# A change to a kernel

A Trainium2 kernel in raw Bass. Each change is traced through the code before it is run; then its result is given, and at the end why.

## The inputs

From the reference program:

~~~python
kernel_name = 'mk_vit_tower_d1_tok_img768_r4_a660a4'
~~~

The reference program's inputs, by name, type and shape:

~~~text
x: float32 [64, 3, 96, 96]
L0_tok_W: float32 [768, 192]
L0_attn_W_attn: float32 [576, 192]
L0_attn_b_attn: float32 [576]
L0_attn_W_o: float32 [192, 192]
L0_attn_b_o: float32 [192]
L0_ffn_router_w: float32 [8, 192]
L0_ffn_w1: float32 [8, 192, 768]
L0_ffn_b1: float32 [8, 768]
L0_ffn_w2: float32 [8, 768, 192]
L0_ffn_b2: float32 [8, 192]
~~~

## The kernel

This version passes the check below. Parts that the changes do not touch are left out, as marked.

~~~python
from contextlib import ExitStack
import numpy as np
import concourse.bass as bass
from concourse import mybir
F32 = mybir.dt.float32
F16 = mybir.dt.float16
BF16 = mybir.dt.bfloat16
U32 = mybir.dt.uint32
ALU = mybir.AluOpType
ACT = mybir.ActivationFunctionType
AX = mybir.AxisListType
B, CIN, IMG, PATCH = 64, 3, 96, 16
SIDE = IMG // PATCH
T = SIDE * SIDE
C, HEADS = 192, 12
HD = C // HEADS
E, F = 8, 768
DTOK = CIN * PATCH * PATCH
KT = DTOK // 128
TI = 3
TT = TI * T
NT = -(-B // TI)
HC = C // 2
HCP = 112
HH = HEADS // 2
GH = 3
NG = HEADS // GH
KEYS = GH * T
GC = GH * HD
VD = HD + 1
VG = NG * VD
WQKV = 2 * C + GH * VG
FC = F // 128
LAST = B * T - (NT - 1) * TT
# ... lines 35 to 43 stand in the diff
EPS = 1e-5
# ... lines 45 to 60 stand in the diff
        def sb(name, shape, dt=F32):
            return ctx.enter_context(nc.sbuf_tensor(name, shape, dt))
        def sem(name):
            return ctx.enter_context(nc.semaphore(name))
        H = sb("H", [TT, NT * C])
        XRING, VRING, XSLOTS, WSLOTS = 4, 4, 8, 3
# ... lines 67 to 75 left out
        ONE = sb("ONE", [1, 128], F16)
        IDF = sb("IDF", [128, 128])
        IDH = sb("IDH", [128, 128], F16)
# ... lines 79 to 81 left out
        EID = sb("EID", [TT, E])
        WA = [sb(f"WA{p}", [HC + 1, 2 * WQKV], F16) for p in "hl"]
        WO = [sb(f"WO{p}", [HC + 1, 2 * C], F16) for p in "hl"]
        WR = [sb(f"WR{p}", [HC, 2 * E], F16) for p in "hl"]
        WSTG = sb("WSTG", [128, WSLOTS * F])
        XW = KT * TT
        REG = sb("REG", [128, max(6 * XW, NT * ROW)])
# ... lines 89 to 91 left out
        RB = REG[0:TT, 0:NT * ROW]
# ... lines 93 to 95 left out
        KB = KBR[0:HC, 0:KROW].bitcast(F16)
        WT = [W2[0][:, E * W2E - (2 - p) * KT * C:E * W2E - (1 - p) * KT * C] for p in range(2)]
        cut = [0]
# ... lines 99 to 119 stand in the diff
        SMALL = [(wtok, WT, 128, KT * C), (wqkv, WA, HC + 1, 2 * WQKV), (wo, WO, HC + 1, 2 * C), (wr, WR, HC, 2 * E)]
        RAW, LANDED, at = [], [], E * W2E
        for src, _, rows, cols in SMALL:
            raw = W2[1][:, at - 2 * cols:at].bitcast(F32)
            RAW.append(raw[0:rows, :])
            LANDED.append(raw[0:src.shape[0], :])
# ... lines 126 to 131 stand in the diff
                            (1, W2[1][0:LAST, 6 * 4 * C:7 * 4 * C].bitcast(F32))):
            BATCHES.append((at, tiles, home))
            at += tiles
        XF = [sb(f"XF{n}", [TT, 2 * C]) for n in (1, 2)]
        XP = sb("XP", [TT, 2 * 2 * C], F16)
        QM = [sb(f"QM{p}", [HC, 2 * 2 * DW], F16) for p in "hl"]
        VP = sb("VP", [TT, VRING * GH * 2 * VG], F16)
        VB = sb("VB", [KEYS, VRING * TI * GH * 2 * VG], F16)
        LG = sb("LG", [TT, NT * E])
        MX = sb("MX", [TT, 2 * HEADS])
        PR = sb("PR", [TT, 2 * HEADS * T])
        RD = sb("RD", [TT, 2 * HEADS])
        YF = sb("YF", [TT, 2 * C])
# ... lines 145 to 158 stand in the diff
            return (v.bitcast(dt) if dt != F32 else v)[:, 0:cols]
        const_in, consts_set = sem("const_in"), sem("consts_set")
        raw_in = [sem(f"raw_in{n}") for n in range(4)]
        small_hi, small_lo = sem("small_hi"), sem("small_lo")
        x_in = [sem(f"x_in{n}") for n in range(XSLOTS)]
        xh_done, xl_done, emb_mm, h_done = [sem(n) for n in ("xh_done", "xl_done", "emb_mm", "h_done")]
        st_done, st2_done, mv_done, ln_done, rs_done = [sem(n) for n in ("st_done", "st2_done", "mv_done", "ln_done", "rs_done")]
        n1_row, n1_hi, n1_lo, n1_mm, n1_done = [sem(f"norm1_{n}") for n in ("row", "hi", "lo", "mm", "done")]
        n2_row, n2_hi, n2_lo, n2_mm, n2_done = [sem(f"norm2_{n}") for n in ("row", "hi", "lo", "mm", "done")]
        qk_mm, v_mm = sem("qk_mm"), sem("v_mm")
        qh_done, kh_done, vh_done = sem("qh_done"), sem("kh_done"), sem("vh_done")
        ql_done, kl_done, vl_done = sem("ql_done"), sem("kl_done"), sem("vl_done")
        v_in = [sem(f"v_in{n}") for n in range(2)]
        s_mm, mx_done, sub_done, p_done = sem("s_mm"), sem("mx_done"), sem("sub_done"), sem("p_done")
        pt_mm, pth_done, ptl_done = sem("pt_mm"), sem("pth_done"), sem("ptl_done")
        o_mm, rd_done, yf_done, yh_done, yl_done = [sem(n) for n in ("o_mm", "rd_done", "yf_done", "yh_done", "yl_done")]
        yt_mm, yt_done, op_mm, h2_done = [sem(n) for n in ("yt_mm", "yt_done", "op_mm", "h2_done")]
        r_mm, lg_done, mi_done = sem("r_mm"), sem("lg_done"), sem("mi_done")
        route, gap_exp = sem("route"), sem("gap_exp")
# ... lines 178 to 195 stand in the diff
        def xhl(u, p):
            return XHL[:, (2 * u + p) * XW:(2 * u + p + 1) * XW]
        def htile(t):
            return H[:, ds(t * C, C)]
# ... lines 200 to 226 left out
        PROJ, ROUT = 208, 448
# ... lines 228 to 254 left out
        def _(sp):
# ... lines 256 to 266 left out
            def weights(n):
# ... lines 268 to 272 left out
                else:
                    half = W2E // 2
                    sp.dma_start(WSTG[:, slot:slot + half], w2[:, at * half:(at + 1) * half]).then_inc(w_in[n % WSLOTS], 16)
            sp.dma_start(LANDED[0], wtok).then_inc(raw_in[0], 16)
            for t in range(XSLOTS):
                patches(t)
            for n in range(1, len(SMALL)):
                sp.dma_start(LANDED[n], SMALL[n][0]).then_inc(raw_in[n], 16)
            for dst, src in CONSTS:
                sp.dma_start(dst[:, :], src).then_inc(const_in, 16)
            for t in range(XSLOTS, NT):
                sp.wait_ge(xl_done, t - XSLOTS + 1)
# ... lines 285 to 287 left out
            sp.wait_ge(consts_set, FILLS)
            for i in range(-2, NT + 1):
                for n in pieces(i - 1):
                    if n + WSLOTS < 2 * PIECES:
# ... lines 292 to 329 stand in the diff
                             H[0:home.shape[0], t * C:(t + tiles) * C].rearrange("p (t c) -> p t c", c=C)).then_inc(out_stored, 16)
            sp.wait_ge(out_stored, 16 * len(BATCHES))
        @block.gpsimd
        def _(gp):
            fills = [(EPSV[:, :], EPS / S_X ** 2), (ONE[:, :], S_G), (SCALE[:, :], S_W), (XN[HC:HC + 1, :], 0.0),
# ... lines 335 to 341 left out
            def norm1_row(t):
                need(gp, rs_done, 1 if t < FIRST_NORM else 2)
                need(gp, n1_lo, t - 1)
                nc.gpsimd.tensor_scalar(two(XF[0], t, C), htile(t), MEAN[:, t:t + 1], RS[:, t:t + 1],
                                        ALU.subtract, ALU.mult).then_inc(n1_row, 1)
# ... lines 347 to 358 left out
            def y_low(t):
                need(gp, yh_done, t + 1)
                yp = two(YP, t, 2 * C)
                nc.gpsimd.tensor_tensor(yp[:, C:2 * C], two(YF, t, C), yp[:, 0:C], ALU.subtract).then_inc(yl_done, 1)
# ... lines 363 to 373 left out
            gp.wait_ge(s_mm, NT)
            nc.gpsimd.memset(ONES, 1.0).then_inc(ones_set, 1)
            gp.wait_ge(ones_set, 1)
# ... lines 377 to 404 stand in the diff
            def patch_hi(t):
                act.wait_ge(x_in[t % XSLOTS], 16 * (t // XSLOTS + 1))
                need(act, emb_mm, t - 1)
                nc.scalar.activation(xhl(t % 2, 0), XS[t % XSLOTS], ACT.Copy, scale=S_X).then_inc(xh_done, 1)
            def h_out(t):
                act.wait_ge(emb_mm, t + 1)
                nc.scalar.activation(htile(t), bank(5 + t % 2, TT, C), ACT.Copy, scale=1 / S_XW).then_inc(h_done, 1)
# ... lines 412 to 470 left out
            def step(i):
                if has(i):
                    exps(i)
                for t in norm2_at(i - 1):
                    norm2_out(t)
                if has(i - 1):
                    y_hi(i - 1)
                if has(i + 2):
                    qk_hi(i + 2)
                if has(i + 3):
                    v_hi(i + 3)
                if group_end(i - 2):
                    inverse_deviation(group(i - 2))
                if has(i):
                    probs_hi(i)
                if has(i - 1):
                    y_out(i - 1)
                if has(i + 4):
                    norm1_out(i + 4)
                if has(i + 6):
                    norm1_hi(i + 6)
                for t in norm2_at(i):
                    norm2_hi(t)
                for n in pieces(i):
                    piece_hi(n)
# ... lines 496 to 499 left out
            for t in range(NT):
# ... lines 501 to 508 left out
                    act.wait_ge(consts_set, FILLS)
                if t in EMBEDDED:
                    step(EMBEDDED[t])
# ... lines 512 to 538 stand in the diff
                dve.wait_ge(small_hi, n + 1)
                low(SMALL[n][1][1][:, :], RAW[n], S_W, SMALL[n][1][0][:, :]).then_inc(small_lo, 1)
            def patch_lo(t):
# ... lines 542 to 546 left out
            def stats2(t):
                dve.wait_ge(h2_done, t + 1)
# ... lines 549 to 616 left out
            def step(i):
                if has(i):
                    shift(i)
                if has(i - 2):
                    residual(i - 2)
                if has(i - 1):
                    outputs(i - 1)
                if has(i - 2):
                    stats2(i - 2)
                    if group_end(i - 2):
                        variances(group(i - 2))
                for n in pieces(i - 1):
                    piece_lo(n)
                if has(i + 2):
                    qk_lo(i + 2)
                if has(i + 3):
                    v_lo(i + 3)
                for t in norm2_at(i - 1):
                    logits(t)
                if has(i):
                    probs_lo(i)
                if i == 0:
                    refine(1)
                if group_end(i - 2):
                    refine(group(i - 2))
# ... lines 642 to 660 left out
            variances(1)
            for i in range(NT + DRAIN):
                step(i)
# ... lines 664 to 706 stand in the diff
            dve.wait_ge(count, 1)
            nc.vector.tensor_scalar(CNTI, CNTI, 7, None, ALU.logical_shift_right).then_inc(count, 1)
            dve.wait_ge(count, 2)
            nc.vector.tensor_copy(CUM[0][:, E:2 * E], CNTI).then_inc(count, 1)
            for n, d in enumerate((1, 2, 4)):
                dve.wait_ge(count, 3 + n)
                a = CUM[n % 2]
                nc.vector.tensor_tensor(CUM[1 - n % 2][:, E:2 * E], a[:, E:2 * E], a[:, E - d:2 * E - d], ALU.add).then_inc(count, 1)
            dve.wait_ge(count, 6)
            cum = CUM[1]
            nc.vector.tensor_scalar(START, cum[:, E - 1:2 * E - 1], float(ST_), None, ALU.mult).then_inc(count, 1)
# ... lines 718 to 780 stand in the diff
                for k in range(TOPK):
                    if k:
                        dve.wait_ge(summed, 2 * n + 1)
                    h = H[0:home.shape[0], t * C:(t + tiles) * C].rearrange("p (t c) -> p t c", c=C)
# ... lines 785 to 792 stand in the diff
                n = 0
                for k in range(KT):
                    for a, b in PRODUCTS:
                        ins = nc.tensor.matmul(bank(5 + t % 2, TT, C), xhl(t % 2, a)[:, k * TT:(k + 1) * TT], WT[b][:, k * C:(k + 1) * C],
                                               start=n == 0, stop=n == 3 * KT - 1)
                        n += 1
                ins.then_inc(emb_mm, 1)
            def norm1_transpose(t):
# ... lines 801 to 805 left out
                for n in range(4):
                    ins = nc.tensor.transpose(bank(7, HC, 4 * TT, F16)[:, n * TT:(n + 1) * TT], xp[:, n * HC:(n + 1) * HC], IDH[0:TT, 0:TT])
                ins.then_inc(n1_mm, 1)
            def norm2_transpose(i, t):
# ... lines 810 to 813 left out
                for n in range(4):
                    ins = nc.tensor.transpose(bank(7, HC, 4 * TT, F16)[:, n * TT:(n + 1) * TT], rows2(t, n * HC, HC), IDH[0:TT, 0:TT])
                ins.then_inc(n2_mm, 1)
            def qk(t):
# ... lines 818 to 820 left out
                for j in range(4):
                    n = 0
                    for c in range(2):
                        for a, b in PRODUCTS:
                            ins = nc.tensor.matmul(bank(0, 128, 4 * TT)[:, j * TT:(j + 1) * TT],
# ... lines 826 to 828 left out
            def v(t):
# ... lines 830 to 832 left out
                for c in range(2):
                    for a, b in PRODUCTS:
                        ins = nc.tensor.matmul(bank(1, TT, GH * VG), xn(t, a, c), WA[b][:, c * WQKV + 2 * C:(c + 1) * WQKV], start=n == 0, stop=n == 5)
                        n += 1
                ins.then_inc(v_mm, 1)
            def scores(t):
# ... lines 839 to 843 left out
                for c in range(2):
                    for b in range(TI):
                        for p, q in PRODUCTS:
                            at = (2 * (t % 2) + c) * DW + b * TT
                            for r in range(3):
                                ins = nc.tensor.matmul(bank(2 + r, 128, 4 * T)[:, c * 2 * T:(c + 1) * 2 * T], QM[p][r * 32:(r + 1) * 32, at:at + 128],
# ... lines 850 to 876 left out
            def transpose_y(t):
# ... lines 878 to 882 left out
                for n in range(4):
                    ins = nc.tensor.transpose(bank(7, HC, 8 * TT, F16)[:, (4 + n) * TT:(5 + n) * TT], yp[:, n * HC:(n + 1) * HC], IDH[0:TT, 0:TT])
                ins.then_inc(yt_mm, 1)
            def project(t):
# ... lines 887 to 891 left out
                for c in range(2):
                    for a, b in PRODUCTS:
                        at = t % 2 * 4 * ST_ + (2 * a + c) * ST_
                        ins = nc.tensor.matmul(bank(6, TT, 512)[:, PROJ:PROJ + C], YT[:, at:at + TT], WO[b][:, c * C:(c + 1) * C], start=n == 0, stop=n == 5)
                        n += 1
                ins.then_inc(op_mm, 1)
            def router(i, t):
# ... lines 899 to 903 left out
                for c in range(2):
                    for a, b in PRODUCTS:
                        at = (2 * a + c) * TT
                        ins = nc.tensor.matmul(bank(6, TT, 512)[:, ROUT:ROUT + E], two(XT, t, 4 * TT)[:, at:at + TT], WR[b][:, c * E:(c + 1) * E],
# ... lines 908 to 910 left out
            def step(i):
                if has(i):
                    scores(i)
                if has(i - 2):
                    project(i - 2)
                if has(i - 1):
                    outputs(i - 1)
                for t in norm2_at(i - 1):
                    norm2_transpose(i, t)
                if has(i + 2):
                    qk(i + 2)
                if has(i + 3):
                    v(i + 3)
                for t in norm2_at(i - 1):
                    router(i, t)
                if has(i):
                    transpose_probs(i)
                if has(i + 4):
                    norm1_transpose(i + 4)
                if has(i - 1):
                    transpose_y(i - 1)
            pe.wait_ge(small_lo, 1)
            for t in range(NT):
# ... lines 934 to 936 left out
                    pe.wait_ge(small_lo, len(SMALL))
                    pe.wait_ge(consts_set, FILLS)
                if t in EMBEDDED:
# ... lines 940 to 960 stand in the diff
            def w2_at(e, f):
                if f == FC:
                    return [W2[p][0:1, ds(e * W2E + FC * C, C)] for p in range(2)]
                return [W2[p][:, ds(e * W2E + f * C, C)] for p in range(2)]
# ... lines 965 to 968 left out
                for ap in w1_at(e, f).values():
                    address(ap, LAST_COLUMN)
            def down_addresses(e, f):
# ... lines 972 to 979 stand in the diff
                    k = 0
                    for c in range(2):
                        for a, b in PRODUCTS:
                            at = u * 4 * ST_ + (2 * b + c) * ST_
                            ins = nc.tensor.matmul(bank(2 * u + f // (FC // 2), 128, FC // 2 * ST_)[:, w:w + ST_],
                                                   weights[a, c], YT[:, at:at + ST_], start=k == 0, stop=k == 5)
                            k += 1
                    if below is not None:
                        down_addresses(below, f)
                if below is not None:
# ... lines 990 to 997 stand in the diff
                        at = (u * FC + f) * ST_
                        nc.tensor.matmul(bank(4 + u, ST_, C), GP[a][:, at:at + ST_], weights[b],
                                         start=(f, a, b) == (0, 0, 0), stop=False)
                    if ahead is not None:
                        up_addresses(ahead, f)
                for p in range(2):
                    ins = nc.tensor.matmul(bank(4 + u, ST_, C), ONE[:, :], w2_at(e, FC)[p], start=False, stop=p == 1)
                ins.then_inc(down_mm, 1)
            def experts(s, n):
# ... lines 1007 to 1026 stand in the diff
                u = s % 2
                if s + 3 in range(LOADED, NS, LOADED):
                    load_experts(s + 3)
# ... lines 1030 to 1036 stand in the diff
    import concourse.bacc as bacc
    from concourse.bass_utils import run_bass_kernel_spmd
    def arr(name):
        return np.asarray(inputs[name])
# ... lines 1041 to 1061 left out
    tok = np.arange(TT)
    data = {
# ... lines 1064 to 1070 left out
        "idf": np.eye(128, dtype=np.float32),
        "idh": np.eye(128, dtype=np.float16),
        "selq": np.pad(np.arange(T)[:, None] == tok[None, :] % T, ((0, 0), (0, 128 - TT))).astype(ml_dtypes.bfloat16),
        "causal": np.where(np.arange(T)[:, None] >= np.arange(T)[None, :], 0.0, -1e30).astype(ml_dtypes.bfloat16),
# ... lines 1075 to 1094 stand in the diff
    return np.asarray(r.results[0]["out"]).reshape(B, T, C)
~~~

## The check

Each version is built for the chip and then run in the instruction-level simulator with its race detector on. The run must end, and the outputs must be finite and agree with the reference within bounds. A version can fail by a data race, a semaphore race, a deadlock, NaN or inf, wrong values, a read of memory that it has not written, or a refusal by the build. The simulator fills memory that was never written with NaN and refuses most reads of bytes that still belong to an earlier tile. The race detector takes semaphore waits and drains, with what follows from them, as order. Queue order serves between TensorE's matmuls and transposes, except in the row-tile case below; on another engine it does not order a compute instruction's write after an earlier compute instruction's read, whatever the distance. It also counts as data races, when nothing orders them, two engines on one PSUM bank and 32-partition quadrant, reads included; two matmuls from different row tiles of one tiling mode into one bank and quadrant; and two Pool instructions in which different Q7 cores both read or both write the same 16 partitions, the cores being counted from each operand's start partition. A wait on an engine's compute instruction covers its earlier compute instructions. Most reads of SBUF or PSUM bytes last written under another tensor's name are refused, padding included.

## Change 1, to the kernel above

~~~diff
--- before.py
+++ after.py
@@ -35,9 +35,11 @@
 TOPK = 2
 ST_ = 128
 NS = TOPK * B * T // ST_ + E - 1
-ROW = C + 4
-TOKEN, FIRST, GAP, SECOND = range(C, ROW)
+GAP, SECOND, ROW = C, C + 1, C + 2
+PLANE = 128
 SPARE = NS * ST_
+CODED = 2048 // PLANE
+CODES = 2 * TOPK
 S_X, S_W = 2.0 ** 8, 2.0 ** 10
 S_XW = S_X * S_W
 S_Q, S_V, S_P, S_G = 2.0 ** 6, 2.0 ** 8, 2.0 ** 12, 2.0 ** 6
@@ -45,16 +47,11 @@
 PRODUCTS = [(0, 0), (0, 1), (1, 0)]
 LAST_COLUMN = 2 * 127
 LOADED = 8
-CR = 2
-def DONE(t):
-    return t + 1 + CR
-def FREE2(t):
-    return t + 1
 def need(engine, signal, count):
     if count > 0:
         engine.wait_ge(signal, count)
 def build(nc, xt, wtok, wqkv, wo, wr, w1, w2, idf, idh, selq, causal, kmask, eid,
-          before, tileno, tokens, real, empty, slots, yrows, out):
+          before, tileno, iota, codes, spare, real, xrows, yrows, out):
     ds = bass.ds
     ctx = ExitStack()
     with ctx:
@@ -99,21 +96,19 @@
         def after(cols):
             cut[0] += cols
             return KBR[:, cut[0] - cols:cut[0]]
-        XR = [after(C) for _ in range(2)]
-        XM = [after(ROW - C) for _ in range(2)]
         YO = [after(C) for _ in range(2)]
-        IDX = [after(1).bitcast(U32) for _ in range(2)]
-        MATCH = [after(1) for _ in range(2)]
-        GATE = [after(1) for _ in range(2)]
         BEFORE = after(64).bitcast(F16)[0:TT]
         ONES = after(64).bitcast(F16)[0:TT]
-        TILENO, TOKENS, REAL = after(NS), after(NT)[0:TT], after(1)[0:TT]
+        IOTA = after(64).bitcast(F16)[0:TT]
+        TILENO, CODE, SPAREROW, REAL = after(NS), after(TOPK * NT)[0:TT], after(NS), after(1)[0:TT]
         EXPF, EXPI = after(NS), after(NS).bitcast(mybir.dt.int32)
-        PASSED = after(NS * (E - 1))
         CNTI = after(E).bitcast(mybir.dt.int32)
         CUM = [after(2 * E) for _ in range(2)]
         START = after(E)
-        JUNK, JUNK2 = after(1), after(1)[0:1]
+        LATE, FOUND = after(TOPK * NS), after(TOPK * NS)
+        ANY, ISFIRST, UNUSED, TWICE, GATE = [after(NS) for _ in range(5)]
+        SOURCE, TARGET = [after(NS).bitcast(U32) for _ in range(2)]
+        JUNK2 = after(1)[0:1]
         DW = TI * (TT + T)
         PTR = sb("PTR", [128, 2 * NG * DW])
         PT = [PTR[0:KEYS, p * NG * DW:(p + 1) * NG * DW].bitcast(F16) for p in range(2)]
@@ -126,6 +121,8 @@
             at -= 2 * cols
         G = PTR[:, 0:2 * F]
         GP = [PTR[:, (2 + p) * F:(3 + p) * F].bitcast(F16) for p in range(2)]
+        XRS = 4
+        XR = [REG[:, 6 * 2 * C + n * ROW:6 * 2 * C + (n + 1) * ROW] for n in range(XRS)]
         BATCHES, at = [], 0
         for tiles, home in ((6, REG[0:TT, 0:6 * 2 * C]), (6, W2[0][0:TT, 0:6 * 4 * C].bitcast(F32)),
                             (6, W2[1][0:TT, 0:6 * 4 * C].bitcast(F32)), (3, W2[0][0:TT, 6 * 4 * C:9 * 4 * C].bitcast(F32)),
@@ -145,14 +142,18 @@
         YP = sb("YP", [TT, 2 * 2 * C], F16)
         YT = sb("YT", [HC + 1, 2 * 4 * ST_], F16)
         XT = sb("XT", [HC, 2 * 4 * TT], F16)
-        M8 = PR[:, 0:NT * E]
-        I8 = PR[:, NT * E:2 * NT * E].bitcast(U32)
-        OH = [WSTG[0:TT, n * NT * E:(n + 1) * NT * E] for n in range(2)]
-        OWN = [WSTG[0:TT, (2 + n) * NT * E:(3 + n) * NT * E] for n in range(2)]
+        OH = WSTG[0:TT, 0:TOPK * NT * E]
+        OWN = WSTG[0:TT, TOPK * NT * E:2 * TOPK * NT * E]
         SLOTS = WSTG[0:TT, 4 * NT * E:5 * NT * E]
         CHOSEN = WSTG[0:TT, 5 * NT * E:5 * NT * E + NT * E // 2].bitcast(F16)
+        SAME, REST = PR[:, 0:NT * E], PR[:, NT * E:2 * NT * E]
+        PASSED = WSTG[:, 6 * NT * E:6 * NT * E + NS * (E - 1)]
         RT = PR[:, 2 * NT * E:2 * NT * E + 8 * NT]
-        SLOTI = PR[:, 2 * NT * E + 8 * NT:2 * NT * E + 10 * NT].bitcast(U32)
+        SLOTF, HIGH, LOW, SLOTI, BITS = [PR[:, 2 * NT * E + (8 + 2 * n) * NT:2 * NT * E + (10 + 2 * n) * NT] for n in range(5)]
+        SLOTI, BITS = SLOTI.bitcast(U32), BITS.bitcast(U32)
+        HSTEP = NS + 1
+        AT_LOW = PTR[0:TT, 0:TOPK * NT * ST_ // 2].bitcast(F16)
+        AT_HIGH = VB[0:TT, 0:TOPK * NT * HSTEP]
         PSA = ctx.enter_context(nc.psum_tensor("PSA", [128, 8 * 512], F32))
         def bank(n, rows, cols, dt=F32):
             v = PSA[0:rows, n * 512:(n + 1) * 512]
@@ -178,18 +179,16 @@
         b2_in = sem("b2_in")
         w_in = [sem(f"w_in{n}") for n in range(WSLOTS)]
         w_hi, w_lo = sem("w_hi"), sem("w_lo")
-        later_in, ones_set, empty_in = sem("later_in"), sem("ones_set"), sem("empty_in")
-        rank_mm, count, dispatched = sem("rank_mm"), sem("count"), sem("dispatched")
-        rows_in = [sem(f"rows_in{n}") for n in range(2)]
-        meta_in = [sem(f"meta_in{n}") for n in range(2)]
-        match_done, gate_done, xr_mm, xt_done = sem("match_done"), sem("gate_done"), sem("xr_mm"), sem("xt_done")
+        later_in, ones_set, rows_stored = sem("later_in"), sem("ones_set"), sem("rows_stored")
+        rank_mm, count, placed, table_mm, table = sem("rank_mm"), sem("count"), sem("placed"), sem("table_mm"), sem("table")
+        rows_in = [sem(f"rows_in{n}") for n in range(XRS)]
+        gate_done, xr_mm, xt_done = sem("gate_done"), sem("xr_mm"), sem("xt_done")
         up_mm, gelu_done, gh_done, gl_done, down_mm, y_done = [sem(n) for n in ("up_mm", "gelu_done", "gh_done", "gl_done", "down_mm", "y_done")]
-        store_turn = sem("store_turn")
         y_stored = [sem(f"y_stored{u}") for u in range(2)]
         parts_in, summed, out_stored = [sem(f"parts_in{n}") for n in range(len(BATCHES))], sem("summed"), sem("out_stored")
         CONSTS = [(IDF, idf), (IDH, idh), (SELQ, selq), (CAUS, causal), (KM, kmask), (EID, eid)]
-        LATER = [(BEFORE, before), (TILENO, tileno), (TOKENS, tokens), (REAL, real)]
-        ROUTED = 15
+        LATER = [(REAL, real), (BEFORE, before), (TILENO, tileno), (IOTA, iota), (CODE, codes), (SPAREROW, spare)]
+        CHOICE, GATES, COUNTED = 13, 18, 17
         FILLS = 11
         V_IN = 16 * TI * GH
         block = ctx.enter_context(nc.Block())
@@ -292,38 +291,19 @@
                         weights(n + WSLOTS)
                 if has(i + 2) and i % 2 == 0:
                     values_in(i + 2)
-            sp.dma_start(slots.rearrange("(p n) c -> p (n c)", p=ST_), empty.rearrange("(p n) c -> p (n c)", p=ST_)).then_inc(empty_in, 16)
             sp.wait_ge(s_mm, NT)
             for dst, src in LATER:
                 sp.dma_start(dst, src).then_inc(later_in, 16)
-            sp.wait_ge(dispatched, 16 * TOPK * NT)
-            sp.wait_ge(empty_in, 16)
-            def load_rows(s, u, free):
-                if free:
-                    sp.wait_ge(xr_mm, FREE2(s))
-                sp.dma_start(XR[u], slots[ds(s * ST_, ST_), 0:C]).then_inc(rows_in[u], 16)
-            def load_meta(s, u, free):
-                if free:
-                    sp.wait_ge(gate_done, FREE2(s))
-                sp.dma_start(XM[u], slots[ds(s * ST_, ST_), C:ROW]).then_inc(meta_in[u], 16)
-            load_rows(0, 0, False)
-            load_rows(1, 1, False)
-            load_meta(0, 0, False)
-            load_meta(1, 1, False)
-            load_rows(2, 0, True)
-            load_rows(3, 1, True)
-            with sp.Fori(0, (NS - 5) // 2) as i:
-                for u in range(2):
-                    load_rows(i * 2 + (4 + u), u, True)
-                    load_meta(i * 2 + (2 + u), u, True)
-            load_rows(NS - 1, 0, True)
-            for s in range(NS - 3, NS):
-                load_meta(s, s % 2, True)
+            sp.wait_ge(n2_lo, NT)
+            sp.wait_ge(route, GATES)
+            home = xrows.rearrange("(t p) c -> p t c", p=PLANE)
+            sp.dma_start(home[0:TT, 0:NT - 1, :], RB.rearrange("p (t c) -> p t c", c=ROW)[:, 0:NT - 1, :]).then_inc(rows_stored, 16)
+            sp.dma_start(home[0:LAST, NT - 1, :], RB[0:LAST, (NT - 1) * ROW:NT * ROW]).then_inc(rows_stored, 16)
             for u in range(2):
                 sp.wait_ge(y_stored[u], 16 * ((NS + 1 - u) // 2))
             for n, (t, tiles, home) in enumerate(BATCHES):
-                rows = yrows[t * TT * TOPK:min((t + tiles) * TT, B * T) * TOPK, :].rearrange("(t p k) c -> p t (k c)", t=tiles, k=TOPK)
-                sp.dma_start(home.rearrange("p (t c) -> p t c", t=tiles), rows).then_inc(parts_in[n], 16)
+                rows = yrows[t * PLANE * TOPK:(t + tiles) * PLANE * TOPK, :].rearrange("(t p k) c -> p t (k c)", t=tiles, k=TOPK)
+                sp.dma_start(home.rearrange("p (t c) -> p t c", t=tiles), rows[0:home.shape[0]]).then_inc(parts_in[n], 16)
             for n, (t, tiles, home) in enumerate(BATCHES):
                 sp.wait_ge(summed, 2 * n + 2)
                 sp.dma_start(out[t * TT:min((t + tiles) * TT, B * T), :].rearrange("(t p) c -> p t c", t=tiles),
@@ -377,28 +357,26 @@
             nc.gpsimd.memset(CUM[0], 0.0).then_inc(ones_set, 1)
             gp.wait_ge(ones_set, 2)
             nc.gpsimd.memset(CUM[1], 0.0).then_inc(ones_set, 1)
-            gp.wait_ge(empty_in, 16)
-            gp.wait_ge(route, ROUTED)
-            for t in range(NT):
-                n = TT if t < NT - 1 else LAST
-                for k in range(TOPK):
-                    gp.indirect_dma_start(out=slots, out_offset=bass.IndirectOffsetOnAxis(ap=SLOTI[0:n, k * NT + t:k * NT + t + 1], axis=0),
-                                          in_=RB[0:n, t * ROW:(t + 1) * ROW], in_offset=None).then_inc(dispatched, 16)
-            def store_rows(s, u, first=False):
-                if not first:
-                    gp.wait_ge(store_turn, s)
-                gp.wait_ge(y_done, DONE(s))
-                nc.gpsimd.tensor_tensor(JUNK[0:1, :], CUM[0][0:1, 0:1], CUM[0][0:1, 0:1], ALU.add).then_inc(store_turn, 1)
-                gp.indirect_dma_start(out=yrows, out_offset=bass.IndirectOffsetOnAxis(ap=IDX[u], axis=0),
-                                      in_=YO[u], in_offset=None).then_inc(y_stored[u], 16)
-            store_rows(0, 0, True)
-            with gp.Fori(0, (NS - 1) // 2) as i:
-                for v in (1, 2):
-                    store_rows(i * 2 + v, v % 2)
+            def gather_rows(s):
+                need(gp, xr_mm, s - XRS + 1)
+                need(gp, gate_done, s - XRS + 1)
+                gp.indirect_dma_start(out=XR[s % XRS], out_offset=None, in_=xrows,
+                                      in_offset=bass.IndirectOffsetOnAxis(ap=SOURCE[:, s:s + 1], axis=0)).then_inc(rows_in[s % XRS], 16)
+            def store_rows(s):
+                gp.wait_ge(y_done, s + 1)
+                gp.indirect_dma_start(out=yrows, out_offset=bass.IndirectOffsetOnAxis(ap=TARGET[:, s:s + 1], axis=0),
+                                      in_=YO[s % 2], in_offset=None).then_inc(y_stored[s % 2], 16)
+            gp.wait_ge(rows_stored, 32)
+            gp.wait_ge(table, 5)
+            for s in range(6):
+                gather_rows(s)
+            gp.wait_ge(table, 10)
+            for s in range(NS):
+                store_rows(s)
+                if s + 6 < NS:
+                    gather_rows(s + 6)
         @block.scalar
         def _(act):
-            for s in (gelu_done, gh_done):
-                act.sem_inc(s, CR)
             def small_hi_part(n):
                 act.wait_ge(raw_in[n], 16)
                 nc.scalar.activation(SMALL[n][1][0][:, :], RAW[n], ACT.Copy, scale=S_W).then_inc(small_hi, 1)
@@ -512,27 +490,23 @@
             inverse_deviation(1)
             for i in range(NT + DRAIN):
                 step(i)
-            act.wait_ge(route, 3)
+            act.wait_ge(route, 10)
             nc.scalar.activation(RT[:, NT:2 * NT], RT[:, 0:NT], ACT.Exp, scale=1 / S_XW).then_inc(gap_exp, 1)
             nc.scalar.activation(JUNK2, EPSV[0:1, :], ACT.Gelu).then_inc(gap_exp, 1)
             def hidden(s, u):
                 g = G[:, u * F:(u + 1) * F]
-                act.wait_ge(up_mm, DONE(s))
-                act.wait_ge(gl_done, FREE2(s))
+                act.wait_ge(up_mm, s + 1)
+                need(act, gl_done, s - 1)
                 nc.scalar.activation(g.rearrange("p (h c) -> p h c", h=2),
                                      PSA[:, 2 * u * 512:(2 * u + 2) * 512].rearrange("p (h c) -> p h c", h=2)[:, :, 0:F // 2],
                                      ACT.Gelu, scale=1 / S_XW).then_inc(gelu_done, 1)
-                act.wait_ge(gelu_done, DONE(s))
-                act.wait_ge(down_mm, FREE2(s))
+                act.wait_ge(gelu_done, s + 1)
+                need(act, down_mm, s - 1)
                 nc.scalar.activation(GP[0][:, u * F:(u + 1) * F], g, ACT.Copy, scale=S_G).then_inc(gh_done, 1)
-            with act.Fori(0, (NS - 1) // 6) as i:
-                for v in range(6):
-                    hidden(i * 6 + v, v % 2)
-            hidden(NS - 1, 0)
+            for s in range(NS):
+                hidden(s, s % 2)
         @block.vector
         def _(dve):
-            for s in (gl_done, gate_done, xt_done, y_done):
-                dve.sem_inc(s, CR)
             def low(dst, src, scale, hi):
                 return nc.vector.scalar_tensor_tensor(dst, src, scale, hi, ALU.mult, ALU.subtract)
             def small_lo_part(n):
@@ -664,43 +638,46 @@
             dve.wait_ge(lg_done, NT)
             dve.wait_ge(pt_mm, NT)
             dve.wait_ge(w_lo, 2 * PIECES)
-            for t in range(NT):
-                nc.vector.max(M8[:, t * E:(t + 1) * E], LG[:, t * E:(t + 1) * E]).then_inc(mi_done, 1)
-            for t in range(NT):
-                dve.wait_ge(mi_done, t + 1)
-                nc.vector.max_index(I8[:, t * E:(t + 1) * E], M8[:, t * E:(t + 1) * E], LG[:, t * E:(t + 1) * E]).then_inc(mi_done, 1)
-            dve.wait_ge(mi_done, 2 * NT)
-            m8 = M8.rearrange("p (t e) -> p t e", e=E)
-            i8 = I8.rearrange("p (t e) -> p t e", e=E)
-            col = [RT[:, n * NT:(n + 1) * NT] for n in range(8)]
-            nc.vector.tensor_tensor(col[0], m8[:, :, 1], m8[:, :, 0], ALU.subtract).then_inc(route, 1)
-            for k in range(2):
-                nc.vector.tensor_copy(col[2 + k], i8[:, :, k]).then_inc(route, 1)
-            dve.wait_ge(route, 3)
-            for k in range(2):
-                nc.vector.tensor_tensor(OH[k].rearrange("p (t e) -> p t e", e=E), EID[:, :].unsqueeze(1).to_broadcast([TT, NT, E]),
-                                        col[2 + k].unsqueeze(2).to_broadcast([TT, NT, E]), ALU.is_equal).then_inc(route, 1)
             def routed(n):
                 dve.wait_ge(route, n)
-            own3 = [OH[k].rearrange("p (t e) -> p t e", e=E) for k in range(2)]
-            routed(5)
-            dve.wait_ge(later_in, 16 * len(LATER))
-            nc.vector.tensor_tensor(CHOSEN, OH[0], OH[1], ALU.add).then_inc(route, 1)
-            routed(6)
+            def by_expert(ap):
+                return ap.rearrange("p (t e) -> p t e", e=E)
+            def over_experts(ap):
+                return ap.unsqueeze(2).to_broadcast([TT, NT, E])
+            col = [RT[:, n * NT:(n + 1) * NT] for n in range(8)]
+            oh = [OH[:, k * NT * E:(k + 1) * NT * E] for k in range(TOPK)]
+            eid = EID[:, :].unsqueeze(1).to_broadcast([TT, NT, E])
+            for k, (logit, best, place) in enumerate(((LG[:, :], col[2], col[4]), (REST, col[3], col[5]))):
+                n = 6 * k
+                nc.vector.tensor_reduce(best, by_expert(logit), AX.X, ALU.max).then_inc(route, 1)
+                routed(n + 1)
+                nc.vector.tensor_tensor(by_expert(SAME), by_expert(logit), over_experts(best), ALU.is_equal).then_inc(route, 1)
+                routed(n + 2)
+                nc.vector.tensor_tensor(by_expert(SAME), by_expert(SAME), eid, ALU.mult).then_inc(route, 1)
+                routed(n + 3)
+                nc.vector.tensor_reduce(place, by_expert(SAME), AX.X, ALU.max).then_inc(route, 1)
+                routed(n + 4)
+                nc.vector.tensor_tensor(by_expert(oh[k]), eid, over_experts(place), ALU.is_equal).then_inc(route, 1)
+                routed(n + 5)
+                if k == 0:
+                    nc.vector.scalar_tensor_tensor(REST, oh[0], -1e30, LG[:, :], ALU.mult, ALU.add).then_inc(route, 1)
+                    routed(n + 6)
+                else:
+                    nc.vector.tensor_tensor(CHOSEN, oh[0], oh[1], ALU.add).then_inc(route, 1)
+                    dve.wait_ge(later_in, 16 * len(LATER))
+                    routed(n + 6)
             last = CHOSEN[:, (NT - 1) * E:NT * E]
             nc.vector.tensor_scalar(last, last, REAL[:, 0:1], None, ALU.mult).then_inc(route, 1)
+            nc.vector.tensor_tensor(col[0], col[3], col[2], ALU.subtract).then_inc(route, 1)
             carry = RB.rearrange("p (t c) -> p t c", c=ROW)
             dve.wait_ge(gap_exp, 1)
-            nc.vector.tensor_scalar(col[4], col[1], 1.0, S_G * S_W, ALU.add, ALU.mult).then_inc(route, 1)
-            routed(8)
-            nc.vector.reciprocal(col[4], col[4]).then_inc(route, 1)
-            routed(9)
-            nc.vector.tensor_tensor(col[5], col[4], col[1], ALU.mult).then_inc(route, 1)
-            routed(10)
-            nc.vector.tensor_tensor(carry[:, :, GAP], col[4], col[5], ALU.subtract).then_inc(route, 1)
-            nc.vector.tensor_copy(carry[:, :, SECOND], col[5]).then_inc(route, 1)
-            nc.vector.tensor_copy(carry[:, :, FIRST], col[2]).then_inc(route, 1)
-            nc.vector.tensor_copy(carry[:, :, TOKEN], TOKENS).then_inc(route, 1)
+            nc.vector.tensor_scalar(col[6], col[1], 1.0, S_G * S_W, ALU.add, ALU.mult).then_inc(route, 1)
+            routed(15)
+            nc.vector.reciprocal(col[6], col[6]).then_inc(route, 1)
+            routed(16)
+            nc.vector.tensor_tensor(carry[:, :, SECOND], col[6], col[1], ALU.mult).then_inc(route, 1)
+            routed(17)
+            nc.vector.tensor_tensor(carry[:, :, GAP], col[6], carry[:, :, SECOND], ALU.subtract).then_inc(route, 1)
             dve.wait_ge(rank_mm, 1)
             dve.wait_ge(ones_set, 3)
             nc.vector.tensor_scalar(CNTI, bank(7, ST_, E), float(ST_ - 1), None, ALU.add).then_inc(count, 1)
@@ -718,63 +695,80 @@
             passed = PASSED.rearrange("p (s e) -> p s e", e=E - 1)
             nc.vector.tensor_tensor(passed, TILENO.unsqueeze(2).to_broadcast([ST_, NS, E - 1]),
                                     cum[:, E:2 * E - 1].unsqueeze(1).to_broadcast([ST_, NS, E - 1]), ALU.is_ge).then_inc(count, 1)
-            dve.wait_ge(count, 7)
-            nc.vector.tensor_tensor(SLOTS.rearrange("p (t e) -> p t e", e=E), bank(6, TT, NT * E).rearrange("p (t e) -> p t e", e=E),
+            dve.wait_ge(count, 8)
+            nc.vector.tensor_reduce(EXPF, passed, AX.X, ALU.add).then_inc(count, 1)
+            dve.wait_ge(count, 9)
+            nc.vector.tensor_copy(EXPI, EXPF).then_inc(count, 1)
+            dve.wait_ge(rank_mm, 2)
+            nc.vector.tensor_tensor(by_expert(SLOTS), by_expert(bank(6, TT, NT * E)),
                                     START[0:TT].unsqueeze(1).to_broadcast([TT, NT, E]), ALU.add).then_inc(count, 1)
-            dve.wait_ge(count, 9)
-            nc.vector.tensor_reduce(EXPF, passed, AX.X, ALU.add).then_inc(count, 1)
-            for k in range(2):
-                nc.vector.tensor_tensor(OWN[k], OH[k], SLOTS, ALU.mult).then_inc(count, 1)
-            for k in range(2):
-                dve.wait_ge(count, 11 + k)
-                nc.vector.tensor_reduce(col[6 + k], OWN[k].rearrange("p (t e) -> p t e", e=E), AX.X, ALU.add).then_inc(count, 1)
+            dve.wait_ge(count, 11)
+            nc.vector.tensor_tensor(OWN.rearrange("p (k c) -> p k c", k=TOPK), OH.rearrange("p (k c) -> p k c", k=TOPK),
+                                    SLOTS.unsqueeze(1).to_broadcast([TT, TOPK, NT * E]), ALU.mult).then_inc(count, 1)
+            dve.wait_ge(count, 12)
+            nc.vector.tensor_reduce(SLOTF, OWN.rearrange("p (n e) -> p n e", e=E), AX.X, ALU.add).then_inc(count, 1)
+            dve.wait_ge(count, 13)
+            nc.vector.tensor_copy(SLOTI, SLOTF).then_inc(count, 1)
             dve.wait_ge(count, 14)
-            nc.vector.tensor_copy(SLOTI, RT[:, 6 * NT:8 * NT]).then_inc(route, 1)
-            nc.vector.tensor_copy(EXPI, EXPF).then_inc(count, 1)
-            def rows_out(s, u):
-                dve.wait_ge(xr_mm, DONE(s))
-                dve.wait_ge(up_mm, FREE2(s))
+            nc.vector.tensor_scalar(BITS, SLOTI, 7, None, ALU.logical_shift_right).then_inc(count, 1)
+            dve.wait_ge(count, 15)
+            nc.vector.tensor_copy(HIGH, BITS).then_inc(count, 1)
+            dve.wait_ge(count, 16)
+            nc.vector.scalar_tensor_tensor(LOW, HIGH, -float(ST_), SLOTF, ALU.mult, ALU.add).then_inc(count, 1)
+            dve.wait_ge(count, COUNTED)
+            for n in range(TOPK * NT):
+                nc.vector.tensor_scalar(AT_LOW[:, n * ST_:(n + 1) * ST_], IOTA, LOW[:, n:n + 1], None, ALU.is_equal).then_inc(placed, 1)
+                nc.vector.tensor_scalar(AT_HIGH[:, n * HSTEP:n * HSTEP + NS], IOTA[:, 0:NS], HIGH[:, n:n + 1], CODE[:, n:n + 1],
+                                        ALU.is_equal, ALU.mult).then_inc(placed, 1)
+            dve.wait_ge(table_mm, 1)
+            sums = bank(5, ST_, CODES * NS).rearrange("p (k h s) -> p k h s", k=TOPK, h=2)
+            late, found = [ap.rearrange("p (k s) -> p k s", k=TOPK) for ap in (LATE, FOUND)]
+            nc.vector.tensor_scalar(late, sums[:, :, 1, :], 0.0, float(PLANE * CODED), ALU.is_gt, ALU.mult).then_inc(table, 1)
+            nc.vector.tensor_reduce(found, sums.rearrange("p k h s -> p k s h"), AX.X, ALU.add).then_inc(table, 1)
+            dve.wait_ge(table, 2)
+            nc.vector.tensor_tensor(FOUND, FOUND, LATE, ALU.add).then_inc(table, 1)
+            dve.wait_ge(table, 3)
+            nc.vector.tensor_tensor(ANY, FOUND[:, 0:NS], FOUND[:, NS:2 * NS], ALU.add).then_inc(table, 1)
+            dve.wait_ge(table, 4)
+            nc.vector.tensor_scalar(SOURCE, ANY, -1.0, 0.0, ALU.add, ALU.max).then_inc(table, 1)
+            nc.vector.tensor_scalar(ISFIRST, FOUND[:, 0:NS], 0.0, None, ALU.is_gt).then_inc(table, 1)
+            nc.vector.scalar_tensor_tensor(UNUSED, ANY, 0.0, SPAREROW, ALU.is_equal, ALU.mult).then_inc(table, 1)
+            dve.wait_ge(table, 6)
+            nc.vector.scalar_tensor_tensor(TWICE, ANY, 2.0, ISFIRST, ALU.mult, ALU.subtract).then_inc(table, 1)
+            dve.wait_ge(table, 8)
+            nc.vector.tensor_tensor(TWICE, TWICE, UNUSED, ALU.add).then_inc(table, 1)
+            dve.wait_ge(table, 9)
+            nc.vector.tensor_scalar(TARGET, TWICE, -1.0, None, ALU.add).then_inc(table, 1)
+            def rows_out(s):
+                u = s % 2
+                dve.wait_ge(xr_mm, s + 1)
+                need(dve, up_mm, s - 1)
                 nc.vector.tensor_copy(YT[0:HC, u * 4 * ST_:(u + 1) * 4 * ST_], bank(6 + u, HC, 4 * ST_, F16)).then_inc(xt_done, 1)
-            def hidden_lo(s, u):
-                dve.wait_ge(gh_done, DONE(s))
-                g = slice(u * F, (u + 1) * F)
+                dve.wait_ge(rows_in[s % XRS], 16 * (s // XRS + 1))
+                x = XR[s % XRS]
+                nc.vector.scalar_tensor_tensor(GATE[:, s:s + 1], ISFIRST[:, s:s + 1], x[:, GAP:GAP + 1], x[:, SECOND:SECOND + 1],
+                                               ALU.mult, ALU.add).then_inc(gate_done, 1)
+            def hidden_lo(s):
+                dve.wait_ge(gh_done, s + 1)
+                g = slice(s % 2 * F, (s % 2 + 1) * F)
                 low(GP[1][:, g], G[:, g], S_G, GP[0][:, g]).then_inc(gl_done, 1)
-            def gates(s, u, landed, stored=None):
-                dve.wait_ge(meta_in[u], landed)
-                if stored is not None:
-                    dve.wait_ge(y_stored[u], stored)
-                nc.vector.tensor_tensor(MATCH[u], XM[u][:, 1:2], EXPF[:, ds(s, 1)], ALU.is_equal).then_inc(match_done, 1)
-                dve.wait_ge(match_done, 2 * s + 1)
-                nc.vector.tensor_tensor(IDX[u], XM[u][:, 0:1], MATCH[u], ALU.subtract).then_inc(match_done, 1)
-                nc.vector.scalar_tensor_tensor(GATE[u], MATCH[u], XM[u][:, 2:3], XM[u][:, 3:4], ALU.mult, ALU.add).then_inc(gate_done, 1)
-            def gated(s, u):
-                dve.wait_ge(down_mm, DONE(s))
-                dve.wait_ge(gate_done, DONE(s))
-                dve.wait_ge(match_done, 2 * s + 2)
-                nc.vector.tensor_scalar(YO[u], bank(4 + u, ST_, C), GATE[u][:, 0:1], None, ALU.mult).then_inc(y_done, 1)
-            dve.wait_ge(count, 15)
-            rows_out(0, 0)
-            gates(0, 0, 16)
-            rows_out(1, 1)
-            hidden_lo(0, 0)
-            rows_out(2, 0)
-            hidden_lo(1, 1)
-            rows_out(3, 1)
-            def step(s, u, landed, stored=None):
-                gated(s, u)
-                gates(s + 1, 1 - u, landed, stored)
-                hidden_lo(s + 2, u)
-                rows_out(s + 4, u)
-            step(0, 0, 16)
-            with dve.Fori(0, (NS - 5) // 2) as i:
-                for v in (1, 2):
-                    step(i * 2 + v, v % 2, i * 16 + 32, i * 16 + 16)
-            for s in range(NS - 4, NS):
-                gated(s, s % 2)
-                if s + 1 < NS:
-                    gates(s + 1, 1 - s % 2, 16 * ((s + 1) // 2 + 1), 16 * ((s + 1) // 2))
+            def gated(s):
+                dve.wait_ge(down_mm, s + 1)
+                dve.wait_ge(gate_done, s + 1)
+                need(dve, y_stored[s % 2], 16 * (s // 2))
+                nc.vector.tensor_scalar(YO[s % 2], bank(4 + s % 2, ST_, C), GATE[:, s:s + 1], None, ALU.mult).then_inc(y_done, 1)
+            rows_out(0)
+            rows_out(1)
+            hidden_lo(0)
+            rows_out(2)
+            hidden_lo(1)
+            rows_out(3)
+            for s in range(NS):
+                gated(s)
                 if s + 2 < NS:
-                    hidden_lo(s + 2, s % 2)
+                    hidden_lo(s + 2)
+                if s + 4 < NS:
+                    rows_out(s + 4)
             for n, (t, tiles, home) in enumerate(BATCHES):
                 dve.wait_ge(parts_in[n], 16)
                 part = home.rearrange("p (t k c) -> p t k c", t=tiles, k=TOPK)
@@ -785,8 +779,6 @@
                     nc.vector.tensor_tensor(h, h, part[:, :, k, :], ALU.add).then_inc(summed, 1)
         @block.tensor
         def _(pe):
-            for s in (up_mm, down_mm, xr_mm):
-                pe.sem_inc(s, CR)
             def embed(t):
                 pe.wait_ge(xl_done, t + 1)
                 need(pe, h_done, t - 1)
@@ -940,21 +932,33 @@
                     step(EMBEDDED[t])
             for i in range(NT + DRAIN):
                 step(i)
-            pe.wait_ge(route, 7)
+            pe.wait_ge(route, CHOICE)
             pe.wait_ge(ones_set, 1)
             pe.wait_ge(later_in, 16 * len(LATER))
-            nc.tensor.matmul(bank(6, TT, NT * E), BEFORE[:, 0:TT], CHOSEN, start=True, stop=False)
-            for d in range(1, NT):
-                nc.tensor.matmul(bank(6, TT, NT * E)[:, d * E:NT * E], ONES[:, 0:TT], CHOSEN[:, 0:(NT - d) * E], start=False, stop=d == NT - 1)
+            pe.wait_ge(n1_done, NT)
+            pe.wait_ge(h2_done, NT)
             for t in range(NT):
                 ins = nc.tensor.matmul(bank(7, ST_, E), ONES, CHOSEN[:, t * E:(t + 1) * E], start=t == 0, stop=t == NT - 1)
             ins.then_inc(rank_mm, 1)
-            def transpose_rows(s, u, landed):
-                pe.wait_ge(rows_in[u], landed)
-                pe.wait_ge(xt_done, FREE2(s))
-                x = XR[u].bitcast(F16)
+            nc.tensor.matmul(bank(6, TT, NT * E), BEFORE[:, 0:TT], CHOSEN, start=True, stop=False)
+            for d in range(1, NT):
+                ins = nc.tensor.matmul(bank(6, TT, NT * E)[:, d * E:NT * E], ONES[:, 0:TT], CHOSEN[:, 0:(NT - d) * E], start=False, stop=d == NT - 1)
+            ins.then_inc(rank_mm, 1)
+            codes_of = [(k, t // CODED) for k in range(TOPK) for t in range(NT)]
+            for n, (k, late) in enumerate(codes_of):
+                rows = TT if n % NT < NT - 1 else LAST
+                at = (2 * k + late) * NS
+                pe.wait_ge(placed, 2 * n + 2)
+                ins = nc.tensor.matmul(bank(5, ST_, CODES * NS)[:, at:at + NS], AT_LOW[0:rows, n * ST_:(n + 1) * ST_],
+                                       AT_HIGH[0:rows, n * HSTEP:n * HSTEP + NS], start=(k, late) not in codes_of[:n],
+                                       stop=(k, late) not in codes_of[n + 1:])
+            ins.then_inc(table_mm, 1)
+            def transpose_rows(s):
+                pe.wait_ge(rows_in[s % XRS], 16 * (s // XRS + 1))
+                need(pe, xt_done, s - 1)
+                x = XR[s % XRS].bitcast(F16)
                 for n in range(4):
-                    ins = nc.tensor.transpose(bank(6 + u, HC, 4 * ST_, F16)[:, n * ST_:(n + 1) * ST_], x[:, n * HC:(n + 1) * HC], IDH[:, :])
+                    ins = nc.tensor.transpose(bank(6 + s % 2, HC, 4 * ST_, F16)[:, n * ST_:(n + 1) * ST_], x[:, n * HC:(n + 1) * HC], IDH[:, :])
                 ins.then_inc(xr_mm, 1)
             def w1_at(e, f):
                 return {(p, c): W1[p][:, ds(e * (2 * F) + (c * F + f * 128), 128)] for p in range(2) for c in range(2)}
@@ -972,8 +976,8 @@
                 for ap in w2_at(e, f):
                     address(ap, 0)
             def up(s, u, e, below):
-                pe.wait_ge(xt_done, DONE(s))
-                pe.wait_ge(gelu_done, FREE2(s))
+                pe.wait_ge(xt_done, s + 1)
+                need(pe, gelu_done, s - 1)
                 for f in range(FC):
                     w = f % (FC // 2) * ST_
                     weights = w1_at(e, f)
@@ -990,8 +994,8 @@
                     down_addresses(below, FC)
                 ins.then_inc(up_mm, 1)
             def down(s, u, e, ahead):
-                pe.wait_ge(gl_done, DONE(s))
-                pe.wait_ge(y_done, FREE2(s))
+                pe.wait_ge(gl_done, s + 1)
+                need(pe, y_done, s - 1)
                 for f in range(FC):
                     weights = w2_at(e, f)
                     for a, b in PRODUCTS:
@@ -1007,20 +1011,19 @@
                 return nc.values_load_multi_w_load_instructions(EXPI[0:1, ds(s, n)], [mybir.EngineType.PE],
                                                                 min_val=0, max_val=E - 1,
                                                                 skip_runtime_bounds_check_because="the table counts E - 1 comparisons")[1]
-            pe.wait_ge(count, 15)
-            pe.wait_ge(route, ROUTED)
-            transpose_rows(0, 0, 16)
-            transpose_rows(1, 1, 16)
+            pe.wait_ge(count, 10)
             expert = {}
             def load_experts(s):
                 n = min(LOADED, NS - s)
                 expert.update(zip(range(s, s + n), experts(s, n)))
             load_experts(0)
+            transpose_rows(0)
+            transpose_rows(1)
             for s in range(2):
                 for f in range(FC):
                     up_addresses(expert[s], f)
                 up(s, s, expert[s], None)
-                transpose_rows(s + 2, s, 32)
+                transpose_rows(s + 2)
             for f in range(FC):
                 up_addresses(expert[2], f)
             for s in range(NS):
@@ -1030,7 +1033,7 @@
                 if s + 2 < NS:
                     up(s + 2, u, expert[s + 2], expert[s])
                 if s + 4 < NS:
-                    transpose_rows(s + 4, u, 16 * ((s + 4) // 2 + 1))
+                    transpose_rows(s + 4)
                 down(s, u, expert[s], expert[s + 3] if s + 3 < NS else None)
 def kernel(**inputs):
     import ml_dtypes
@@ -1075,20 +1078,21 @@
         "kmask": np.where(np.arange(HC)[:, None] // HD % 2 == np.arange(2), S_Q / S_XW, 0.0).astype(np.float32),
         "before": (tok[:, None] < np.arange(128)[None, :]).astype(np.float16),
         "tileno": np.tile(np.arange(NS), (ST_, 1)).astype(np.float32),
-        "tokens": (2 * (np.arange(NT)[None, :] * TT + tok[:, None]) + 1).astype(np.float32),
+        "iota": np.tile(np.arange(128), (TT, 1)).astype(np.float16),
+        "codes": np.tile(PLANE * (np.arange(NT) % CODED), TOPK)[None, :].repeat(TT, 0).astype(np.float32) + tok[:, None].astype(np.float32) + 1,
+        "spare": (np.arange(NS)[None, :] * ST_ + np.arange(ST_)[:, None] + TOPK * NT * PLANE + 1).astype(np.float32),
         "real": (tok[:, None] < LAST).astype(np.float32),
-        "empty": np.concatenate([np.zeros((NS * ST_, C)), TOPK * B * T + np.arange(NS * ST_)[:, None], -np.ones((NS * ST_, 1)), np.zeros((NS * ST_, 2))], 1).astype(np.float32),
-        "eid": np.tile(np.arange(E), (TT, 1)).astype(np.float32),
+        "eid": np.tile(E - np.arange(E), (TT, 1)).astype(np.float32),
     }
     nc = bacc.Bacc("TRN2", target_bir_lowering=False, num_devices=1)
     arrays, args = {}, []
-    for name in ("eid", "before", "tileno", "tokens", "real", "empty"):
+    for name in ("eid", "before", "tileno", "iota", "codes", "spare", "real"):
         data[name] = data.pop(name)
     for name, a in data.items():
         arrays[name] = np.ascontiguousarray(a)
         args.append(nc.dram_tensor(name, a.shape, mybir.dt.from_np(a.dtype), kind="ExternalInput").ap())
-    args.append(nc.dram_tensor("slots", (NS * ST_, ROW), F32, kind="Internal").ap())
-    args.append(nc.dram_tensor("yrows", (TOPK * B * T + SPARE, C), F32, kind="Internal").ap())
+    args.append(nc.dram_tensor("xrows", (NT * PLANE, ROW), F32, kind="Internal").ap())
+    args.append(nc.dram_tensor("yrows", (TOPK * NT * PLANE + SPARE, C), F32, kind="Internal").ap())
     args.append(nc.dram_tensor("out", (B * T, C), F32, kind="ExternalOutput").ap())
     build(nc, *args)
     r = run_bass_kernel_spmd(nc, [arrays], core_ids=[0])
~~~

### Trace

1. Constants: ROW 196→194, PLANE, CODED=16, CODES=4; CR, DONE, FREE2 go. KBR: XR, XM, IDX, MATCH go; IOTA, CODE, SPAREROW, LATE, FOUND, ANY, ISFIRST, UNUSED, TWICE, GATE, SOURCE, TARGET come. XR becomes four views of REG. WSTG and PR views change; AT_LOW in PTR, AT_HIGH in VB. Semaphores: `placed`, `table_mm`, `table`, `rows_stored` come. SP: scatter and metadata loads become two stores to xrows. Pool: `gather_rows`, `store_rows`. ACT: `route` count 3→10, loop unrolled. DVE: top-2 by reduces, slot table, new expert steps. PE: rank order swapped, table matmuls in bank 5, unrolled counts. Host: `iota`, `codes`, `spare`, reversed `eid`.

2. Numbers: NT=22, TT=108, LAST=36, NS=2*2304/128+7=43, NT*E=176, HSTEP=44. KBR views formerly took 1397 columns of this list and now take 1299, so that carve shrinks. PTR has 8*432=3456 columns; AT_LOW needs 2816. VB has 4896 columns; AT_HIGH needs 1936. WSTG has 2304; PASSED ends at 1357. PR has 864; BITS ends at 352+18*22=748. XR ends at 2304+776=3080 inside REG, which has at least 4268. All fit.

3. Top-2 selection on DVE. EID holds 8..1, `best` is the row maximum, SAME marks ties times EID, and `place` takes the largest, the lowest expert index. `oh[k]` matches it, and REST drops it by -1e30. Each consumer waits for the preceding count. Arithmetic is sound.

4. Count `route`. Pass k=0 makes six increments: reduce 1, equal 2, mult 3, reduce 4, one-hot 5, REST 6. Pass k=1 makes 7 to 12, CHOSEN being 12. `last` by REAL is 13, which agrees with CHOICE=13. Then `tensor_tensor(col[0], col[3], col[2], ALU.subtract).then_inc(route, 1)` is 14. col[6] is 15, reciprocal 16, SECOND 17, GAP 18, which agrees with GATES=18 and with `routed(15)`, `routed(16)`, `routed(17)`.

5. Who reads col[0]? ACT runs `act.wait_ge(route, 10)` and then `ACT.Exp` from `RT[:, 0:NT]`, which is col[0], into `RT[:, NT:2 * NT]`. Does count 10 cover the write of col[0]? Count 10 is the k=1 `tensor_reduce(place, ...)`. The write is increment 14, four instructions later. In the old code the wait was 3 and the subtraction was increment 1, so it was covered there.

6. Does anything else order the two? DVE waits `gap_exp` ≥ 1 only after issuing the subtraction, so that wait holds col[6] and not col[0]. Between increments 10 and 14 DVE waits for its own route counts and for `later_in`, which is fed by SP DMAs after `s_mm` reaches NT. None depends on the exponential. On the ACT side the wait on 10 is the only printed line between the steps and the Exp. The engines are independent and synchronise only through semaphores, as the Trainium skill's Architecture page says. The ACT read and the DVE write of RT[:, 0:22] are therefore unordered.

7. Which value would be read? PR held probabilities earlier, under the same tensor name, so these columns are likely stale finite numbers rather than never-written bytes. On a schedule where ACT is early, the gates would come from stale data. The detector meets the unordered pair whichever lands first. This is a data race on SBUF.

8. Slot count on DVE. `count`: CNTI 1, shift 2, copy 3, scans 4 to 6, START 7, passed 8, EXPF 9, EXPI 10, SLOTS 11, OWN 12, SLOTF 13, SLOTI 14, BITS 15, HIGH 16, LOW 17. COUNTED=17 and PE's `count` 10 both match.

9. Table matmuls: could `start` destroy a neighbour group's sum? The order is (0,0) for 16 trips, (0,1) for 6, then (1,0), (1,1), never interleaved. `first_mm` clears bits and not data (PSUM page), and each group uses its own 43 columns, 172 of 512. Finished sums survive. Codes reach 128*15+108=2028, exact in fp16. `placed` reaches 2n+2 after both operands of trip n; the last is 88. Closed.

10. Ownership of banks 5, 6, 7. Bank 7 counts follow the added `n1_done` and `h2_done` waits plus CHOICE. DVE reads bank 7 after `rank_mm` 1 and bank 6 after 2. Bank 5 sums are read at table 1 and 2; `down` of s=1 writes bank 5 only after rows gathered behind table 5. Earlier users of bank 5 partly stand in left-out lines; nothing printed contradicts them.

11. Table arithmetic: `table` increments: LATE 1, found 2, FOUND 3, ANY 4, SOURCE 5, ISFIRST 6, UNUSED 7, TWICE 8, TWICE again 9, TARGET 10. Pool's waits of 5 and 10 cover SOURCE and TARGET. A first choice with code c targets 2c-2, a second 2c-1, an empty slot the spare row. Rows match `home.shape[0]` loads from yrows.

12. XR overlays RB columns 2304 to 3079. `gp.wait_ge(rows_stored, 32)` makes both stores complete before the first gather. Does six gathers over four slots hang? Gathers 4 and 5 need xr_mm and gate_done at 1 and 2, produced by `rows_out(0)` and `rows_out(1)` from gathers 0 and 1. At the last trip, s=36 gathers 42 needing 39, reached by transpose and gate 38. No cycle shows.

13. Weighing: the certain fault is ACT's wait of 10 against col[0]'s increment 14. No printed wait orders the pair on any schedule, so the detector should object before the comparison. Wrong gate values would be the second consequence. The forecast is a data race.

Verdict before the run: it fails with a data race (chance of passing: 4 in 100).

### Result

The version failed with a data race.

~~~text
RaceCondition: Single-core race (core 0)
WRITE(PR) without proper synchronization with prior op READ(PR) which is Activation instruction #361, but this WRITE is only synchronized with Activation instructions through #360.
Prior Instruction I-1872 : ACT Activation wait:S[route]>=10 out=[dt.float32@PR_set+374:[[864, 108], [1, 22]]] in=[dt.float32@PR_set+352:[[864, 108], [1, 22]], 0, 0.000003814697265625, 0] func=ActivationFunctionType.Exp  update:S[gap_exp]++1
Current Instruction I-3031 : DVE TensorTensor out=[dt.float32@PR_set+352:[[864, 108], [1, 22]]] in=[dt.float32@PR_set+418:[[864, 108], [1, 22]], dt.float32@PR_set+396:[[864, 108], [1, 22]]] op=AluOpType.subtract  update:S[route]++1
~~~

## Trying a fix

Steps 4 to 6 of the trace found this fault. I-1872 is ACT's Exp, held only by `route` >= 10, reading PR+352, which is col[0]. I-3031 is DVE's subtraction of col[2] (PR+396) from col[3] (PR+418), increment 14. ACT's wait has to reach that count.

~~~diff
--- before.py
+++ after.py
@@ -491,5 +491,5 @@
             for i in range(NT + DRAIN):
                 step(i)
-            act.wait_ge(route, 10)
+            act.wait_ge(route, 14)
             nc.scalar.activation(RT[:, NT:2 * NT], RT[:, 0:NT], ACT.Exp, scale=1 / S_XW).then_inc(gap_exp, 1)
             nc.scalar.activation(JUNK2, EPSV[0:1, :], ACT.Gelu).then_inc(gap_exp, 1)
~~~

Count 14 arrives only with the subtraction, so the exponential reads a finished col[0]. No deadlock follows: DVE first waits for `gap_exp` after it has issued that subtraction, and increment 15 comes after the wait. The counts 13, 15, 16, 17 and 18 stay as they are. The remaining risk is a later fault that this race hid, in the table, the gathers or a left-out bank user; the printed counts there agree. Chance of passing: 86 in 100.

The patched version passed the check.

The run confirms that the wait of 14 closes the race and that no later fault stops this version; it was not run on a chip. The patch cures the fault. Another place to mend is the subtraction itself, whose inputs exist from increment 7; moving it up would shift other counts, `CHOICE` among them.

## Why change 1 failed

A semaphore wait by itself covers a value only if the awaited count cannot be reached before the instruction that writes the value has completed. The rule comes from the code's counts and the Trainium skill's Architecture page: engines synchronize only through semaphores. Before the change ACT waited for 3 and the subtraction was increment 1, so it was covered. A chip would be harmed: an early Exp takes old PR contents and yields wrong gates (not run).

The trace in hindsight. The forecast was right. Steps 4 to 6 decided it. Step 2 is false twice: "formerly took 1397 columns" should be 1413, and "now take 1299" should be 1315, both 16 too low; the carve still shrinks, by 98, so its conclusion holds. Step 12 credits `rows_out` with both counts; of the two only `gate_done` rises there, while `xr_mm` rises in `transpose_rows` on PE, and the conclusion that no cycle shows is unaffected. Step 1 lists the old scatter under SP; it was issued in the Pool block. It also lists GATE among the names that come, but the old carve already had a GATE, of two single columns; only its shape changes. Step 7's "likely stale finite numbers" is a guess, and step 10 rested partly on left-out lines. The first result shows the read coming first. The slot table, the bank sharing and the gather ring were put to the test only by the patched version, which passed with them unchanged. The trace named no second independent fault, and none showed.

To carry over. When instructions that share one counting semaphore are added or reordered, recount the increment that each wait on that semaphore is meant to reach, on whichever engine the wait stands and whether it guards a read or an overwrite, and compare it with the awaited count. Here the wait was raised, but its producer had moved past it.
